# Attention scores computed per head pair as two 64-row matmul streams straight from the split Q/K buffer, replacing the DMA-stacked copies

A Trainium2 kernel in raw Bass, reviewed for correctness before it was run.

## The reference

~~~python
import numpy as np
import jax
import jax.numpy as jnp
def _softmax(x, axis=-1):
    return jax.nn.softmax(x, axis=axis)
def _gelu(x):
    return jax.nn.gelu(x, approximate=True)
def _silu(x):
    return jax.nn.silu(x)
def _sigmoid(x):
    return jax.nn.sigmoid(x)
def _layernorm(x, axis=-1, eps=1e-05):
    m = jnp.mean(x, axis=axis, keepdims=True)
    v = jnp.var(x, axis=axis, keepdims=True)
    return (x - m) / jnp.sqrt(v + eps)
def _scatter_add(tgt, idx, src, axis=0):
    return tgt.at[idx].add(src)
def _segment_sum(src, seg, n):
    return jax.ops.segment_sum(src, seg, n)
kernel_name = 'mk_xattn_ffn_d1_seqx_r4_b57ee9'
def setup_inputs(seed: int=0):
    np.random.seed(seed)
    _w = jnp.asarray
    def _rec_inputs():
        import jax
        import jax.numpy as jnp
        _rk = jax.random.key(seed)
        x = -0.0002928 + 1 * jax.random.normal(jax.random.fold_in(_rk, 1), (32, 256, 256), jnp.float32)
        _lenS = 256 - jax.random.randint(jax.random.fold_in(_rk, 7), (32,), 0, max(1, 256 // 4) + 1, jnp.int32)
        _lenS2 = 256 - jax.random.randint(jax.random.fold_in(_rk, 8), (32,), 0, max(1, 256 // 4) + 1, jnp.int32)
        _ctx_1024P = jax.random.normal(jax.random.fold_in(_rk, 11), (32, 16, 256), jnp.float32)
        _ctx_1024c = jax.random.dirichlet(jax.random.fold_in(_rk, 511), 0.3 * jnp.ones((16,), jnp.float32), (32, 256))
        _ctx_1024t = jnp.einsum('bsk,bkd->bsd', _ctx_1024c, _ctx_1024P)
        _ctx_1024t = _ctx_1024t * jax.lax.rsqrt(jnp.mean(jnp.square(_ctx_1024t)) + 1e-12) * 0.953939
        ctx_1024 = -1.39393e-06 + 0.999914 * (_ctx_1024t + 0.3 * jax.random.normal(jax.random.fold_in(_rk, 611), (32, 256, 256), jnp.float32))
        fside_Bx1xSxS2_0 = -4.48278e-06 + 1.00019 * jax.random.normal(jax.random.fold_in(_rk, 12), (32, 1, 256, 256), jnp.float32)
        return (x, ctx_1024, fside_Bx1xSxS2_0)
    x, ctx_1024, fside_Bx1xSxS2_0 = _rec_inputs()
    def _L0_xattn_setup():
        import jax, jax.numpy as jnp
        import numpy as np
        B, S, D_FF = (2, 512, 256)
        NUM_HEADS, D_KV = (16, 64)
        INNER = NUM_HEADS * D_KV
        key = jax.random.key(seed)
        ks = jax.random.split(key, 8)
        scale = 1.0 / np.sqrt(D_FF)
        return {'q': jax.random.normal(ks[0], (B, S, D_FF), jnp.float32), 'k': jax.random.normal(ks[1], (B, S, D_FF), jnp.float32), 'v': jax.random.normal(ks[2], (B, S, D_FF), jnp.float32), 'attn_mask': jax.random.normal(ks[3], (B, 1, S, S), jnp.float32), 'Wq': jax.random.normal(ks[4], (INNER, D_FF), jnp.float32) * scale, 'Wk': jax.random.normal(ks[5], (INNER, D_FF), jnp.float32) * scale, 'Wv': jax.random.normal(ks[6], (INNER, D_FF), jnp.float32) * scale, 'Wo': jax.random.normal(ks[7], (D_FF, INNER), jnp.float32) * scale, 'num_heads': NUM_HEADS}
    _L0_xattn_all = _L0_xattn_setup()
    _L0_xattn_in = {k: v for k, v in _L0_xattn_all.items() if k in ('Wq', 'Wk', 'Wv', 'Wo')}
    del _L0_xattn_all
    def _L0_ffn_setup():
        import jax, jax.numpy as jnp
        import numpy as np
        from jax import lax
        DIM = 256
        INTER = 128
        N_EXPERTS = 16
        TOPK = 4
        ROUTE_SCALE = 2.5
        VOCAB = 8000
        def _silu_and_mul(gu):
            gate, up = jnp.split(gu, 2, axis=-1)
            return jax.nn.silu(gate) * up
        key = jax.random.key(seed)
        ks = jax.random.split(key, 8)
        x = jax.random.normal(ks[0], (2, 128, DIM), dtype=jnp.float32)
        input_ids = jax.random.randint(ks[1], (2, 128), 0, VOCAB)
        s = 0.02
        gate_w = jax.random.normal(ks[2], (N_EXPERTS, DIM), dtype=jnp.float32) * s
        gate_b = jax.random.normal(ks[3], (N_EXPERTS,), dtype=jnp.float32) * s
        w13 = jax.random.normal(ks[4], (N_EXPERTS, 2 * INTER, DIM), dtype=jnp.float32) * s
        w2 = jax.random.normal(ks[5], (N_EXPERTS, DIM, INTER), dtype=jnp.float32) * s
        w13_s = jax.random.normal(ks[6], (2 * INTER, DIM), dtype=jnp.float32) * s
        w2_s = jax.random.normal(ks[7], (DIM, INTER), dtype=jnp.float32) * s
        return {'x': x, 'input_ids': input_ids, 'gate_w': gate_w, 'gate_b': gate_b, 'w13': w13, 'w2': w2, 'w13_s': w13_s, 'w2_s': w2_s}
    _L0_ffn_all = _L0_ffn_setup()
    _L0_ffn_in = {k: v for k, v in _L0_ffn_all.items() if k in ('input_ids', 'gate_w', 'gate_b', 'w13', 'w2', 'w13_s', 'w2_s')}
    del _L0_ffn_all
    return {'x': x, 'ctx_1024': ctx_1024, 'fside_Bx1xSxS2_0': fside_Bx1xSxS2_0, 'L0_xattn_Wq': _L0_xattn_in['Wq'], 'L0_xattn_Wk': _L0_xattn_in['Wk'], 'L0_xattn_Wv': _L0_xattn_in['Wv'], 'L0_xattn_Wo': _L0_xattn_in['Wo'], 'L0_ffn_input_ids': _L0_ffn_in['input_ids'], 'L0_ffn_gate_w': _L0_ffn_in['gate_w'], 'L0_ffn_gate_b': _L0_ffn_in['gate_b'], 'L0_ffn_w13': _L0_ffn_in['w13'], 'L0_ffn_w2': _L0_ffn_in['w2'], 'L0_ffn_w13_s': _L0_ffn_in['w13_s'], 'L0_ffn_w2_s': _L0_ffn_in['w2_s']}
def reference(x, ctx_1024, fside_Bx1xSxS2_0, L0_xattn_Wq, L0_xattn_Wk, L0_xattn_Wv, L0_xattn_Wo, L0_ffn_input_ids, L0_ffn_gate_w, L0_ffn_gate_b, L0_ffn_w13, L0_ffn_w2, L0_ffn_w13_s, L0_ffn_w2_s):
    import jax
    import jax.numpy as jnp
    def _L0_xattn_ref(q, k, v, attn_mask, Wq, Wk, Wv, Wo, num_heads):
        import jax, jax.numpy as jnp
        import numpy as np
        B, S, D_FF = (2, 512, 256)
        NUM_HEADS, D_KV = (16, 64)
        INNER = NUM_HEADS * D_KV
        b, s, _ = q.shape
        def proj_heads(x, W):
            y = jnp.einsum('bsd,ed->bse', x, W)
            return y.reshape(b, s, num_heads, -1).transpose(0, 2, 1, 3)
        qh = proj_heads(q, Wq)
        kh = proj_heads(k, Wk)
        vh = proj_heads(v, Wv)
        scores = jnp.einsum('bhqd,bhkd->bhqk', qh, kh) + attn_mask
        probs = jax.nn.softmax(scores, axis=-1)
        ctx = jnp.einsum('bhqk,bhkd->bhqd', probs, vh)
        ctx = ctx.transpose(0, 2, 1, 3).reshape(b, s, -1)
        return jnp.einsum('bse,de->bsd', ctx, Wo)
    def _L0_ffn_ref(x, input_ids, gate_w, gate_b, w13, w2, w13_s, w2_s):
        import jax, jax.numpy as jnp
        import numpy as np
        from jax import lax
        DIM = 256
        INTER = 128
        N_EXPERTS = 16
        TOPK = 4
        ROUTE_SCALE = 2.5
        VOCAB = 8000
        def _silu_and_mul(gu):
            gate, up = jnp.split(gu, 2, axis=-1)
            return jax.nn.silu(gate) * up
        B, S, D = x.shape
        xt = x.reshape(-1, D)
        T = xt.shape[0]
        scores = jax.nn.sigmoid(xt.astype(jnp.float32) @ gate_w.T)
        biased = scores + gate_b
        _, idx = lax.top_k(biased, TOPK)
        w = jnp.take_along_axis(scores, idx, axis=-1)
        w = w / jnp.sum(w, axis=-1, keepdims=True)
        w = w * ROUTE_SCALE
        comb = jnp.zeros((T, N_EXPERTS), jnp.float32)
        comb = comb.at[jnp.arange(T)[:, None], idx].add(w)
        comb = comb.astype(x.dtype)
        def expert_body(y, args):
            w13_e, w2_e, c_e = args
            h = _silu_and_mul(xt @ w13_e.T)
            return (y + c_e[:, None] * (h @ w2_e.T), None)
        y, _ = lax.scan(expert_body, jnp.zeros_like(xt), (w13, w2, comb.T))
        y = y + _silu_and_mul(xt @ w13_s.T) @ w2_s.T
        return y.astype(x.dtype).reshape(B, S, D)
    x = x + _L0_xattn_ref(_layernorm(x, axis=-1), ctx_1024, ctx_1024, fside_Bx1xSxS2_0, L0_xattn_Wq, L0_xattn_Wk, L0_xattn_Wv, L0_xattn_Wo, 16)
    x = x + _L0_ffn_ref(_layernorm(x, axis=-1), L0_ffn_input_ids, L0_ffn_gate_w, L0_ffn_gate_b, L0_ffn_w13, L0_ffn_w2, L0_ffn_w13_s, L0_ffn_w2_s)
    return x
_drawn_inputs = setup_inputs
def setup_inputs(seed=0):
    import zlib
    import numpy as np
    out = dict(_drawn_inputs(seed))
    spreads = {}
    factors = {'L0_ffn_gate_w': 8.0,
     'L0_ffn_gate_b': 8.0,
     'L0_ffn_w13': 8.0,
     'L0_ffn_w2': 8.0,
     'L0_ffn_w13_s': 8.0,
     'L0_ffn_w2_s': 8.0}
    for name, (base, spread) in spreads.items():
        noise = np.random.default_rng([zlib.crc32(name.encode()), seed]).standard_normal(out[name].shape)
        drawn = base * np.exp(spread * noise) if base else spread * noise
        out[name] = jnp.asarray(drawn.astype(out[name].dtype))
    for name, factor in factors.items():
        out[name] = (out[name] * factor).astype(out[name].dtype)
    return out
~~~

## The kernel before

This version passed the check below.

Parts that the change does not touch are left out, as marked.

~~~python
from contextlib import ExitStack
import concourse.bass as bass
from concourse import mybir
F32 = mybir.dt.float32
F32R = mybir.dt.float32r
U32 = mybir.dt.uint32
I32 = mybir.dt.int32
BF16 = mybir.dt.bfloat16
ALU = mybir.AluOpType
ACT = mybir.ActivationFunctionType
AXX = mybir.AxisListType.X
P = 128
EPS = 1e-5
TOPK = 4
ROUTE_SCALE = 2.5
BIG = 3.0e38
DMA = 16
N_EXPERTS = 16
ATTENTION_WIDTH = 1024
EXPERT_WIDTH = 128
BATCH_TOKENS = 256
BATCH_TILES = BATCH_TOKENS // P
GROUP_BATCHES = (26, 6)
GROUPS = len(GROUP_BATCHES)
GROUP_START = [sum(GROUP_BATCHES[:g]) for g in range(GROUPS + 1)]
EARLY = GROUP_START[-1] - 1
SET_BATCHES = 2
SET_TILES = SET_BATCHES * BATCH_TILES
SETS = GROUP_START[-1] // SET_BATCHES
GROUP_SETS = [n // SET_BATCHES for n in GROUP_BATCHES]
FIRST_SET = [start // SET_BATCHES for start in GROUP_START]
EARLY_SETS = SETS - 2
CLEAR_ROWS = 2 * P
# ... lines 34 to 38 left out
PAIRS_OF = [units_filled(FIRST_SET[g + 1] - 1) for g in range(GROUPS)]
TABLE_COLUMNS = [-(-2 * pairs // P) for pairs in PAIRS_OF]
ROUND_TO_TILE = float(P * 2 ** 23)
QUAD_TILES = 4
ROUND_DOWN_TILE = 1.5 * P * 2 ** 23
ROUND_DOWN_QUAD = 1.5 * QUAD_TILES * P * 2 ** 23
ROUND_DOWN_EXPERTS = 1.5 * N_EXPERTS * 2 ** 23
# ... lines 46 to 65 left out
def f32(ap):
    return ap.bitcast(F32)
def split_products(eng, out, left, right, first=True, last=True):
    eng.matmul(out, left[0], right[0], start=first, stop=False)
    eng.matmul(out, left[0], right[1], start=False, stop=False)
    return eng.matmul(out, left[1], right[0], start=False, stop=last)
class Shared:
    def __init__(self, ctx, nc, B, S, D, n_exp):
        def sb(name, shape, dt=F32):
            return ctx.enter_context(nc.sbuf_tensor(name, shape, dt))
        def sem(name):
            return ctx.enter_context(nc.semaphore(name))
# ... lines 78 to 114 left out
        self.sorted_rows = [nc.dram_tensor(f"sorted_rows{g}", [2 * PAIRS_OF[g] * P, D], F32, kind="Internal").ap()
                            for g in range(GROUPS)]
        self.xn_rows = nc.dram_tensor("xn_rows", [EARLY, S, D], F32, kind="Internal").ap()
# ... lines 118 to 132 left out
    def cleared_here(self, eng, s):
        eng.wait_ge(self.s_zero[s % 2], DMA * sum(self.clears_of(n) for n in range(s % 2, s + 1, 2)))
    def scattered_here(self, eng, b):
        g = sum(b >= start for start in GROUP_START[1:GROUPS])
        turns = (b - GROUP_START[g]) // 2 + 1
        eng.wait_ge(self.s_scat[g][b % 2], BATCH_TILES * TOPK * DMA * turns)
class Router:
    LEAD = N_EXPERTS // 2
    def __init__(self, ctx, nc, shared):
        def sb(what, shape, dt=F32):
            return ctx.enter_context(nc.sbuf_tensor("r_" + what, shape, dt))
        def sem(what):
            return ctx.enter_context(nc.semaphore("r_" + what))
# ... lines 146 to 170 left out
    LEADS = 4
# ... lines 172 to 178 left out
    SET_STEPS = 16
# ... lines 180 to 226 left out
    RANK_COLUMNS = (SET_TILES + 1) * N_EXPERTS
# ... lines 228 to 243 left out
    PLACE_STEPS = 23
# ... lines 245 to 342 left out
def emit_attention(nc, shared, block, ident_dram, gate_wT, gate_b, iota, x, ctxT, mask, wqT, wkT, wvT, woT, x2, w13_sT, w2_sT, w13T, w2T):
    B, S, D = x.shape
    INNER = wqT.shape[1]
    DH = 64
    H = INNER // DH
    NT = S // P
    NK = D // P
    NP = H // 2
    NE = INNER // P
    G = B * H
    EXP_LAG, T_LAG, PV_LAG, SUM_LAG = 1, 3, 4, 5
    E_RING, PT_RING, QK_RING = 5, 3, 3
    QK_LEAD = QK_RING - 1
    CM_STEP, CS_STEP = 1, 3
    BN_STEPS, AG_STEP, XN_STEPS, XT_STEP = (0, 2), 4, (6, 8), 9
    V_STEPS = (12 - H, 13 - H, 4, 5)
    WO_STEPS = (14, H, H + 6, H + 8)
    BN2_STEPS, AG2_STEP, XN2_STEP, XN_OUT_STEP, RT_STEP, LG_STEP, LT_STEP = (10, 11), 12, 13, 0, 2, 7, 8
    END_STEPS = 2
    router = shared.router
    SET_FROM = [(SET_BATCHES * s + SET_BATCHES + 1) * H + LT_STEP + 1 for s in range(SETS - 1)]
    RANK_STEP = 10
    RANKS_AT = [(SET_BATCHES * s + SET_BATCHES + 2) * H + RANK_STEP for s in range(EARLY_SETS)]
    CHOICE_AT = {10: (0,), 11: (1,), 13: (2, 3), 14: (4,), 15: (5, 6), 17: (7, 8), 19: (11,), 21: (9,), 22: (10,), 23: (12, 13), 24: (14, 15)}
    def choice_start(s):
        return (SET_BATCHES * s + SET_BATCHES + 1) * H
    PLACES = 2
# ... lines 370 to 373 left out
    SCATTER_STEPS = 1.9
# ... lines 375 to 384 left out
    shared.scattered_before = scattered
    assert len(scatter_at) == scattered * BATCH_TILES * TOPK and len(reload_at) == scattered and max(scatter_at) < G
    TABLE_AT = RANKS_AT[FIRST_SET[1] - 1] + 4 + (router.PLACE_STEPS - 1) // PLACES
    SHARED_STEP = G - H + V_STEPS[-1] + 3
    WEIGHTS_STEP = G - 4
    clear_after = [(s, n) for s in range(SETS) for n in range(units_filled(s) - shared.clears_of(s), units_filled(s))]
    FIRST_CLEAR = 3
    with ExitStack() as ctx:
        def sb(name, shape, dt=F32):
            return ctx.enter_context(nc.sbuf_tensor(name, shape, dt))
        def sem(name):
            return ctx.enter_context(nc.semaphore(name))
# ... lines 397 to 402 left out
        CW = NT * S
# ... lines 404 to 407 left out
        EC = CW // D
        chunks += [(woT[c * P:(c + EC) * P, :].rearrange("(k p) n -> p k n", p=P), [part[:, c:c + EC, :] for part in wo])
                   for c in range(0, NE, EC)]
        W_V, W_O = 3 * NK * INNER // CW, len(chunks)
        HALF = W_V // 2
        K_HERE, Q_HERE, V_HERE = ([half_at * HALF + NK * n for half_at in range(2)] for n in (1, 2, 3))
        LATER_STEPS, WO_FROM = 3, 5
# ... lines 415 to 422 left out
        s_x2out = shared.s_rows_out
        assert len(s_x2out) == x_in.size
        xn = shared.rows.tile(2)
        xnT = [pair_of(f"xnT{i}", [P, NK, S]) for i in range(2)]
        cT = [pair_of(f"cT{i}", [P, NK, S]) for i in range(2)]
        V = sb("V", [P, NT, NP, 4, DH], F32R)
        att = pair_of("att", [P, NE, S])
        att_sum = [sb(f"att_sum{i}", [P, S]) for i in range(2)]
        K_HI, Q_HI, K_LO, Q_LO = range(4)
        qk_sp = [sb(f"qk_sp{i}", [P, 4, S], F32R) for i in range(QK_RING)]
        qk_st = [sb(f"qk_st{i}", [P, 2, 3, S], F32R) for i in range(2)]
        s_qkst = [[sem(f"s_qkst{i}_{a}") for a in range(2)] for i in range(2)]
        s_qkz = sem("s_qkz")
        E = [sb(f"E{i}", [P, NT, S]) for i in range(E_RING)]
        PT = [pair_of(f"PT{i}", [P, NT, S]) for i in range(PT_RING)]
        ways = shared.rows.tiles[:2] + x_in.tiles[2:0:-1] + E + [c_in.tiles[1], m_in.tiles[1]]
        left_by = {11: 0, 12: 1, 13: 2, 14: 11, 15: 12}
        ways += [ways[first] for first in (0, 1, 2, 0, 1)]
        assert len(ways) == W_O and W_V == 12
        def staged(i):
            buf = ways[i][:, :, :]
# ... lines 444 to 455 left out
        COPIES = P // (2 * N_EXPERTS)
# ... lines 457 to 464 left out
        pj = [ctx.enter_context(nc.psum_tensor(f"pj{i}", [P, 512], F32)) for i in range(2)]
        pS = [ctx.enter_context(nc.psum_tensor(f"pS{i}", [P, NT, S], F32)) for i in range(2)]
        pT = [ctx.enter_context(nc.psum_tensor(f"pT{i}", [P, NT, S], F32)) for i in range(2)]
        pV = [ctx.enter_context(nc.psum_tensor(f"pV{i}", [P, 512], F32)) for i in range(2)]
        s_whi, s_wlo = sem("s_whi"), sem("s_wlo")
        s_olo, s_small, s_sum = sem("s_olo"), sem("s_small"), sem("s_sum")
        s_stage = shared.s_weights
        assert len(s_stage) == W_O
        s_const = sem("s_const")
        s_pj, s_hi, s_pjfree = sem("s_pj"), sem("s_hi"), sem("s_pjfree")
        s_S, s_T, s_PV = sem("s_S"), sem("s_T"), sem("s_PV")
        s_max, s_exp, s_rinv, s_norm = sem("s_max"), sem("s_exp"), sem("s_rinv"), sem("s_norm")
        s_pthi, s_ptlo, s_atthi, s_attlo = sem("s_pthi"), sem("s_ptlo"), sem("s_atthi"), sem("s_attlo")
        s_bn, s_agg, s_veps, s_rstd, s_xn = sem("s_bn"), sem("s_agg"), sem("s_veps"), sem("s_rstd"), sem("s_xn")
        s_chi, s_clo = sem("s_chi"), sem("s_clo")
        uses, number = {}, {}
        def use(step, what):
            number[what] = len(number)
            uses.setdefault(step, []).append(what)
        FIRST = -1
        for what in [("xT", 0)] + [(kind, pair) for kind in "kq" for pair in range(QK_LEAD)]:
            use(FIRST, what)
        for g in range(G - H + WO_STEPS[-1] + 1):
            b, h = divmod(g, H)
            if g < G and g // 2 + QK_LEAD < G // 2:
                use(g, ("kq"[g % 2], g // 2 + QK_LEAD))
            for part, at in enumerate(WO_STEPS):
                n, late = divmod(g - at, H)
                if late == 0 and 0 <= n < B:
                    use(g, ("wo", n, part))
# ... lines 495 to 503 left out
            if g in RANKS_AT:
                use(g, ("rk", RANKS_AT.index(g)))
            for part, at in enumerate(V_STEPS):
                n, late = divmod(g - at, H)
                if late == 0 and n < B and (n or at >= 0):
                    use(g, ("v", n, part))
# ... lines 510 to 523 left out
        WO_LAST = 2 * NT - 1
        assert len(V_STEPS) == 2 * NT == len(WO_STEPS)
        def qk_buf(pair):
            return pair % QK_RING
        def half(a):
            return slice(a * DH, (a + 1) * DH)
        def stacked_here(eng, pair, a):
            eng.wait_ge(s_qkst[pair % 2][a], 2 * DMA * (pair // 2 + 1))
        shared.finished = [(s_pj, len(number)), (shared.s_warm, 1), (router.s_weight, SETS - 1), (s_attlo, G // 2)]
        @block.sync
        def _(sp):
            def load_x(n):
                if n < B:
                    if n >= x_in.size:
                        sp.wait_ge(s_x2out[n % x_in.size], DMA * (n // x_in.size))
                        sp.wait_ge(s_xn2, NT * (min(n - x_in.size, EARLY - 1) + 1))
                    sp.dma_start(x_in.tile(n)[:, :, :], x[n].rearrange("(p t) d -> p t d", p=P)).then_inc(x_in.sem(n), DMA)
            def load_context(n):
                if n < B:
                    if n >= c_in.size:
                        sp.wait_ge(s_clo, n - c_in.size + 1)
                    elif n:
                        sp.wait_ge(s_wlo, ways.index(c_in.tile(n)) + 1)
                    sp.dma_start(c_in.tile(n)[:, :, :], ctxT[n].rearrange("(p k) s -> p k s", p=P)).then_inc(c_in.sem(n), DMA)
            def load_mask(n):
                if n < B:
                    if n >= 2:
                        sp.wait_ge(s_max, H * (n - 1))
                    elif n:
                        sp.wait_ge(s_wlo, ways.index(m_in.tile(n)) + 1)
                    sp.dma_start(m_in.tile(n)[:, :, :], mask[n, 0].rearrange("(p t) s -> p t s", p=P)).then_inc(m_in.sem(n), DMA)
            def load_weights(i):
                if i in left_by:
                    first = left_by[i]
                    if first < W_V:
                        sp.wait_ge(s_wlo, first + 1)
                    else:
                        sp.wait_ge(s_olo, first - W_V + 1)
                sp.dma_start(staged(i), chunks[i][0]).then_inc(s_stage[i], DMA)
            def stack(pair):
                src, to = qk_sp[qk_buf(pair)], qk_st[pair % 2]
                sp.wait_ge(s_pjfree, number[("q", pair)] + 1)
                if pair == 0:
                    sp.wait_ge(s_qkz, 4)
                for a in range(2):
                    if pair >= 2:
                        sp.wait_ge(s_S, 2 * (pair - 2) + a + 1)
                    sp.dma_start(f32(to[half(a), a, :, :]), f32(src[half(a), K_HI:Q_LO, :])).then_inc(s_qkst[pair % 2][a], DMA)
                    sp.dma_start(f32(to[half(1 - a), a, 0:2, :]), f32(src[half(a), K_HI:Q_LO + 1:Q_LO, :])).then_inc(
                        s_qkst[pair % 2][a], DMA)
            def store(b):
                sp.wait_ge(s_pjfree, number[("wo", b, WO_LAST)] + 1)
                sp.dma_start(x2[b].rearrange("(p t) d -> p t d", p=P), x_in.tile(b)[:, :, :]).then_inc(
                    s_x2out[b % x_in.size], DMA)
            def clear_sorted(s, n):
                if s == n == 0:
                    sp.wait_ge(s_qkz, 4)
                if s >= 2 and n == units_filled(s) - shared.clears_of(s):
                    shared.cleared_here(sp, s - 2)
                to = shared.sorted_rows[group_of(s)].rearrange("(c p r) d -> c p r d", p=DH, r=CLEAR_ROWS // DH)
                zeros = f32(qk_st[0][half(1), 0, K_LO, :])
                sp.dma_start(to[n], zeros.unsqueeze(1).broadcast_to([DH, CLEAR_ROWS // DH, D])).then_inc(shared.s_zero[s % 2], DMA)
            def store_normed(b):
                sp.wait_ge(s_xn2, NT * (b + 1))
                sp.dma_start(shared.xn_rows[b].rearrange("(p t) d -> p t d", p=P), xn2[b % 2][:, :, :]).then_inc(
                    shared.s_xnout[b % 2], DMA)
            def load_normed(b):
                sp.wait_ge(shared.s_xnout[b % 2], DMA * (b // 2 + 1))
                if b >= sv.size:
                    shared.scattered_here(sp, b - sv.size)
                sp.dma_start(sv.tile(b)[:, :, :], shared.xn_rows[b].rearrange("(p t) d -> p t d", p=P)).then_inc(sv.sem(b), DMA)
            load_x(0)
            load_context(0)
            sp.dma_start(ident[:, :], ident_dram).then_inc(shared.s_ident, DMA)
            for i in range(Q_HERE[0]):
                load_weights(i)
            load_mask(0)
            for i in range(Q_HERE[0], W_V):
                load_weights(i)
            for pair in range(QK_LEAD):
                stack(pair)
            sp.wait_ge(s_wlo, ways.index(x_in.tile(1)) + 1)
            load_x(1)
            for i in range(W_V, W_V + 2):
                load_weights(i)
            sp.dma_start(shared.gate[:, :, :], gate_wT.rearrange("(k p) e -> p k e", p=P)).then_inc(shared.s_gate, DMA)
            sp.dma_start(shared.gate_b[:, :], gate_b.partition_broadcast(P)).then_inc(shared.s_gate, DMA)
            sp.dma_start(shared.iota[:, :], iota).then_inc(shared.s_gate, DMA)
            for g in steps:
                b, h = divmod(g, H)
                for what in uses.get(g, ()):
                    if what[0] == "q":
                        stack(what[1])
                        if 0 <= what[1] - FIRST_CLEAR < len(clear_after):
                            clear_sorted(*clear_after[what[1] - FIRST_CLEAR])
                if LATER_STEPS <= g < LATER_STEPS + 2:
                    load_weights(W_O - 2 + g - LATER_STEPS)
                if g == WO_FROM + W_O - W_V:
                    sp.wait_ge(s_olo, W_O - W_V)
                    load_x(2)
                if h == XN_OUT_STEP and 0 <= b - 2 < EARLY:
# ... lines 625 to 627 left out
                if g == SHARED_STEP - 6:
                    sp.wait_ge(s_clo, B)
                    for m, source in ((0, w13_sT.rearrange("(k p) n -> p k n", p=P)), (1, w2_sT)):
                        to = c_in.tiles[m][:, 0, :] if m else c_in.tiles[m][:, :, :]
                        sp.dma_start(to, source).then_inc(shared.s_sw, DMA)
                    sp.wait_ge(s_pj, number[("xT", B - 1)] + 1)
                    sp.dma_start(xn[:, :, :], shared.xn_rows[0].rearrange("(p t) d -> p t d", p=P)).then_inc(shared.s_first_rows, DMA)
# ... lines 635 to 646 left out
                    store(b - 1)
                    load_x(b + 2)
        @block.gpsimd
        def _(pool):
            pool.memset(mhalf[:, :], -0.5).then_inc(s_const, 1)
            pool.wait_ge(s_const, 1)
            for i in range(2):
                for a in range(2):
                    pool.memset(f32(qk_st[i][half(1 - a), a, K_LO, :]), 0.0).then_inc(s_qkz, 1)
            pool.wait_ge(s_qkz, 4)
            pool.memset(shared.ones[:, :], 1.0).then_inc(s_ones, 1)
            pool.wait_ge(s_ones, 1)
            pool.iota(rowcol[:, :], [[1, P]], base=0, channel_multiplier=-1,
                      allow_small_or_imprecise_dtypes=True).then_inc(s_iota, 1)
            pool.iota(shared.tile_at[:, :], [[P * P, max(TABLE_COLUMNS)]], base=0, channel_multiplier=P,
                      allow_small_or_imprecise_dtypes=True).then_inc(s_iota, 1)
            router.clear_leads(pool)
            pool.wait_ge(router.s_lead, router.LEADS)
            def split_context(b):
# ... lines 666 to 669 left out
                pool.tensor_copy(hi[:, :, :], c_in.tile(b)[:, :, :]).then_inc(s_chi, 1)
                pool.wait_ge(s_chi, b + 1)
                pool.tensor_tensor(lo[:, :, :], c_in.tile(b)[:, :, :], f32(hi[:, :, :]), ALU.subtract).then_inc(s_clo, 1)
# ... lines 673 to 686 left out
            def apply_norm2(b):
# ... lines 688 to 691 left out
                for t in range(NT):
                    pool.tensor_scalar(xn2[b % 2][:, t, :], x_in.tile(b)[:, t, :], mv2[:, t, 0:1], rstd2[:, t:t + 1],
                                       ALU.subtract, ALU.mult).then_inc(s_xn2, 1)
            def scatter(b, t, j):
# ... lines 696 to 701 left out
                pool.indirect_dma_start(
                    out=shared.sorted_rows[g], out_offset=bass.IndirectOffsetOnAxis(ap=shared.slot[:, b * NT + t, j:j + 1], axis=0),
                    in_=sv.tile(b)[:, t, :], in_offset=None).then_inc(shared.s_scat[g][b % 2], DMA)
            inverse_std(0)
            split_context(0)
            for g in range(G):
                b, h = divmod(g, H)
                if wo_weight(g) is not None:
                    i = wo_weight(g)
# ... lines 711 to 730 left out
                for s, k in place_at.get(g, ()):
                    if k == 0:
                        pool.wait_ge(s_pjfree, number[("rk", s)] + 1)
                    router.place(pool, router.placing, s, k)
                if g in scatter_at:
# ... lines 736 to 739 left out
        def _(pe):
            def bank(what):
                n = number[what]
                if n >= 2:
                    pe.wait_ge(s_pjfree, n - 1)
                return pj[n % 2]
            def fill(what):
# ... lines 747 to 760 left out
                elif kind == "lg":
                    if n == 0:
                        pe.wait_ge(s_gatelo, 1)
                    pe.wait_ge(s_pjfree, number[("rT", n)] + 1)
                    for k in range(NK):
                        for part in range(2):
                            last = pe.matmul(ps[:, 0:S], gate[:, k, :, :].rearrange("p c n -> p (c n)"), xrT[part][:, k, :],
                                             start=k + part == 0, stop=k == NK - 1 and part == 1)
                elif kind == "lt":
                    pe.wait_ge(s_pjfree, number[("lg", min((n + 1) * SET_BATCHES, EARLY) - 1)] + 1)
                    last = pe.transpose(ps[:, 0:P], lgT[:, :], ident[:, :])
                elif kind == "rk":
                    last = router.ranks(pe, n, ps)
                elif kind == "v":
                    pe.wait_ge(s_clo, n + 1)
                    half_at, t = divmod(what[2], NT)
                    if n == 0 and t == 0:
                        pe.wait_ge(s_wlo, V_HERE[half_at])
# ... lines 779 to 782 left out
                elif kind == "q":
                    b, j = divmod(n, NP)
                    if b == 0 and j % (NP // 2) == 0:
                        pe.wait_ge(s_wlo, Q_HERE[2 * j // NP])
                    pe.wait_ge(s_pjfree, number[("xT", b)] + 1)
                    for k in range(NK):
                        last = split_products(
                            pe, ps[:, 0:S], [w[:, k, j * P:(j + 1) * P] for w in wq],
                            [a[:, k, :] for a in xnT[b % 2]], k == 0, k == NK - 1)
                elif kind == "k":
                    b, j = divmod(n, NP)
                    if b == 0 and j % (NP // 2) == 0:
                        pe.wait_ge(s_wlo, K_HERE[2 * j // NP])
# ... lines 796 to 800 left out
                else:
                    if n == 0:
                        pe.wait_ge(s_olo, W_O - W_V)
                    half_at, t = divmod(what[2], NT)
                    first, end = half_at * NE // 2, (half_at + 1) * NE // 2
                    for k in range(first, end):
                        pe.wait_ge(s_attlo, n * NP + k + 1)
                        last = split_products(pe, ps[:, 0:D], [a[:, k, t * P:(t + 1) * P] for a in att],
                                              [w[:, k, :] for w in wo], k == first, k == end - 1)
                last.then_inc(s_pj, 1)
            def scores(g):
                pair, a = divmod(g, 2)
                plain, stacked = qk_sp[qk_buf(pair)], qk_st[pair % 2]
                stacked_here(pe, pair, a)
                if g >= 2:
                    pe.wait_ge(s_max, g - 1)
                for t in range(NT):
                    at = slice(t * P, (t + 1) * P)
                    pe.matmul(pS[g % 2][:, t, :], stacked[:, a, Q_HI, at], stacked[:, a, K_HI, :], start=True, stop=False)
                    last = pe.matmul(pS[g % 2][:, t, :], plain[:, Q_HI, at], stacked[:, a, K_LO, :], start=False, stop=True)
                last.then_inc(s_S, 1)
            def transpose_probs(g):
                pe.wait_ge(s_norm, g + 1)
                if g >= 2:
                    pe.wait_ge(s_ptlo, g - 1)
                e = E[g % E_RING]
# ... lines 827 to 830 left out
            def values(g):
                pair, a = divmod(g, 2)
                b, j = divmod(pair, NP)
                pe.wait_ge(s_ptlo, g + 1)
                if a == 0 and j % (NP // 2) == 0:
                    pe.wait_ge(s_pjfree, number[("v", b, NT - 1 if j == 0 else 2 * NT - 1)] + 1)
                if g >= 2:
                    pe.wait_ge(s_sum, g - 1)
# ... lines 839 to 841 left out
                                         PT[g % PT_RING][part][:, k, :], start=k + part == 0, stop=k == NT - 1 and part == 1)
                last.then_inc(s_PV, 1)
            pe.wait_ge(shared.s_ident, DMA)
            for what in uses[FIRST]:
                fill(what)
            for g in steps:
                if 0 <= g < G:
                    scores(g)
                todo = uses.get(g, ())
                for what in todo[:1]:
                    fill(what)
                if 0 <= g - T_LAG < G:
                    transpose_probs(g - T_LAG)
                for what in todo[1:2]:
# ... lines 856 to 861 left out
        def _(act):
# ... lines 863 to 865 left out
            def hi_part(what):
# ... lines 867 to 879 left out
                elif kind == "v":
                    half_at, t = divmod(what[2], NT)
                    if n and t == 0:
                        act.wait_ge(s_PV, (n - 1) * H + (half_at + 1) * H // 2)
                    j = half_at * NP // 2
                    last = act.activation(V[:, t, j:j + NP // 2, 0:4:3, :],
                                          ps[:, :].rearrange("p (j a d) -> p j a d", a=2, d=DH), ACT.Copy)
                else:
                    if n >= QK_RING:
                        act.wait_ge(s_S, 2 * (n - QK_RING + 1))
                    last = act.activation(qk_sp[qk_buf(n)][:, K_HI if kind == "k" else Q_HI, :], ps[:, 0:S], ACT.Copy)
                last.then_inc(s_hi, 1)
            start_up(weight_hi, hi_part)
            for g in steps:
                for i in later_weights(g):
                    weight_hi(i)
# ... lines 896 to 898 left out
                if 0 <= n < G:
                    act.wait_ge(s_max, n + 1)
                    if n >= E_RING:
                        act.wait_ge(s_rinv, n - E_RING + 1)
# ... lines 903 to 908 left out
                if 0 <= n < G:
                    pair, a = divmod(n, 2)
                    act.wait_ge(s_PV, n + 1)
                    if pair >= 2:
                        act.wait_ge(s_attlo, pair - 1)
                    act.activation(att_sum[pair % 2][half(a), :], pV[n % 2][half(1 - a), 0:S], ACT.Copy).then_inc(s_small, 1)
                todo = uses.get(g, ())
                for what in todo[:1]:
# ... lines 917 to 925 left out
                if 0 <= n < G and n % 2:
                    pair = n // 2
                    b, j = divmod(pair, NP)
                    act.wait_ge(s_sum, n + 1)
                    if b and j % (NP // 2) == 0:
                        act.wait_ge(s_pj, number[("wo", b - 1, NT - 1 if j == 0 else WO_LAST)] + 1)
                    act.activation(att[0][:, j, :], att_sum[pair % 2][:, :], ACT.Copy).then_inc(s_atthi, 1)
                if g == H:
                    act.wait_ge(shared.s_gate, 3 * DMA)
                    act.activation(gate[:, :, :, 0:N_EXPERTS], shared.gate[:, :, :].unsqueeze(2).broadcast_to([P, NK, COPIES, N_EXPERTS]),
                                   ACT.Copy).then_inc(s_gatehi, 1)
                if g == SHARED_STEP:
# ... lines 938 to 942 left out
                if g in SET_FROM:
                    t = SET_FROM.index(g)
                    act.wait_ge(s_pjfree, number[("lt", t)] + 1)
                    router.exponentials(act, t)
            act.activation(shared.warm[:, :], shared.gate_b[:, 0:1], ACT.Silu).then_inc(shared.s_warm, 1)
        @block.vector
        def _(dve):
            his = [0]
            def statistics(b, t):
                if t == 0:
                    x_in.wait(dve, b)
                dve.bn_stats(st6[:, t, :], x_in.tile(b)[:, t, :]).then_inc(s_bn, 1)
# ... lines 955 to 959 left out
            def apply_norm(b, t):
# ... lines 961 to 964 left out
                dve.tensor_scalar(xn[:, t, :], x_in.tile(b)[:, t, :], mv[:, t, 0:1], rstd[:, t:t + 1],
                                  ALU.subtract, ALU.mult).then_inc(s_xn, 1)
            def statistics2(b, t):
                dve.wait_ge(s_pjfree, number[("wo", b, NT + t)] + 1)
                if b and t == 0:
                    dve.wait_ge(s_xn2, NT * b)
                dve.bn_stats(st62[:, t, :], x_in.tile(b)[:, t, :]).then_inc(s_bn2, 1)
# ... lines 972 to 976 left out
            def lo_part(what):
                kind, n = what[0], what[1]
                ps = pj[number[what] % 2]
                if kind == "lg":
                    dve.wait_ge(s_pj, number[what] + 1)
                    turn, at = divmod(n, SET_BATCHES)
                    if at == 0 and turn:
                        dve.wait_ge(s_pj, number[("lt", turn - 1)] + 1)
                    for t in range(NT):
                        mine = slice((at * NT + t) * 2 * N_EXPERTS, (at * NT + t + 1) * 2 * N_EXPERTS)
                        last = dve.tensor_copy(lgT[mine, :], ps[mine, t * P:(t + 1) * P])
                    last.then_inc(s_pjfree, 1)
                    return
                if kind == "lt":
                    dve.wait_ge(s_pj, number[what] + 1)
                    tiles = min(SET_BATCHES, EARLY - n * SET_BATCHES) * NT
                    dve.reduce_sum(router.sc[n % 2][:, 0:tiles, :],
                                   ps[:, 0:tiles * 2 * N_EXPERTS].rearrange("p (t i e) -> p t e i", t=tiles, i=2), AXX).then_inc(s_pjfree, 1)
                    return
                if kind == "rk":
                    dve.wait_ge(s_pj, number[what] + 1)
                    router.keep_ranks(dve, n, ps).then_inc(s_pjfree, 1)
                    return
                if kind == "wo":
                    dve.wait_ge(s_pj, number[what] + 1)
                    half_at, t = divmod(what[2], NT)
                    if half_at:
                        dve.wait_ge(s_pjfree, number[("wo", n, t)] + 1)
                    xt = x_in.tile(n)[:, t, :]
                    last = dve.tensor_tensor(xt, ps[:, 0:D], xt, ALU.add)
                    last.then_inc(s_pjfree, 1)
                    return
                his[0] += 1
# ... lines 1010 to 1016 left out
                elif kind == "v":
                    half_at, t = divmod(what[2], NT)
                    j = half_at * NP // 2
                    hi, lo = (V[:, t, j:j + NP // 2, at, :] for at in (slice(0, 4, 3), slice(1, 3)))
                    last = dve.tensor_tensor(lo, ps[:, :].rearrange("p (j a d) -> p j a d", a=2, d=DH), f32(hi), ALU.subtract)
                else:
                    plain = qk_sp[qk_buf(n)]
                    hi, lo = (K_HI, K_LO) if kind == "k" else (Q_HI, Q_LO)
                    last = dve.tensor_tensor(plain[:, lo, :], ps[:, 0:S], f32(plain[:, hi, :]), ALU.subtract)
                last.then_inc(s_pjfree, 1)
            def inverse_sums(g):
                r = g % E_RING
# ... lines 1029 to 1040 left out
                apply_norm(0, t)
            start_up(weight_lo, lo_part)
            for g in steps:
                b, h = divmod(g, H)
                if 0 <= g < G:
                    r = g % E_RING
                    dve.wait_ge(s_S, g + 1)
                    if g < E_RING:
                        dve.wait_ge(s_wlo, ways.index(E[g]) + 1)
                    if h == 0:
                        m_in.wait(dve, b)
                    if g >= E_RING:
                        dve.wait_ge(s_T, g - E_RING + 1)
                    for t in range(NT):
                        last = dve.tensor_tensor_reduce(
                            out=E[r][:, t, :], in0=pS[g % 2][:, t, :], in1=m_in.tile(b)[:, t, :], scale=-1.0,
                            scalar=BIG, op0=ALU.add, op1=ALU.min, accum_out=negmax[:, r, t:t + 1])
                    last.then_inc(s_max, 1)
                if 0 <= g - EXP_LAG < G:
                    inverse_sums(g - EXP_LAG)
                n = g - SUM_LAG
                if 0 <= n < G:
                    pair, a = divmod(n, 2)
                    dve.wait_ge(s_small, n + 1)
                    dve.tensor_tensor(att_sum[pair % 2][half(a), :], pV[n % 2][half(a), 0:S],
                                      att_sum[pair % 2][half(a), :], ALU.add).then_inc(s_sum, 1)
                todo = uses.get(g, ())
                for what in todo[:1]:
# ... lines 1069 to 1090 left out
                if g == H:
                    dve.wait_ge(s_gatehi, 1)
                    for k in range(NK):
                        last = dve.tensor_tensor(gate[:, k, :, N_EXPERTS:2 * N_EXPERTS],
                                                 shared.gate[:, k, :].unsqueeze(1).broadcast_to([P, COPIES, N_EXPERTS]),
                                                 f32(gate[:, k, :, 0:N_EXPERTS]), ALU.subtract)
                    last.then_inc(s_gatelo, 1)
# ... lines 1098 to 1115 left out
def emit_experts(nc, shared, block, x2, w13T, w2T, out):
    B, S, D = x2.shape
    N_EXP = w13T.shape[0]
    INTER = w2T.shape[1]
    NT, NK = S // P, D // P
    H1 = 2 * INTER
    LAST = B - 1
    router = shared.router
    assert B == GROUP_START[-1] and N_EXP == N_EXPERTS and S == BATCH_TOKENS and EARLY == LAST
    PARKED, LATE_AT = [0, 1, 2, LAST], 5
# ... lines 1126 to 1129 left out
    ENDING = 5
    waiting = [b for b in range(B) if b not in PARKED]
    for g in range(GROUPS):
        for k in range(PAIRS_OF[g]):
            units.append(("sorted", g, k))
            while len(waiting) > ENDING and first_c[g] + k + 1 >= sorted_before(waiting[0] // SET_BATCHES) + 4 * (waiting[0] % SET_BATCHES) + 2:
                units.append(("dense", waiting.pop(0)))
    units += [("dense", b) for b in waiting]
    units.insert(LATE_AT, ("dense", LAST))
    assert count_of("dense", units) == B
    U = len(units)
    at_dense = {u[1]: i for i, u in enumerate(units) if u[0] == "dense"}
    at_sorted = {first_c[u[1]] + u[2]: i for i, u in enumerate(units) if u[0] == "sorted"}
    in_turn = [u[1] for u in units if u[0] == "dense"]
    turn_of = {b: m for m, b in enumerate(in_turn)}
    before_last = [b for b in in_turn if b != LAST]
    CHOOSE_AT = LATE_AT + 1
    LATE_RANKS = {SETS - 2: 0, SETS - 1: CHOOSE_AT + 9}
    LATE_PLACES = 4
    LATE_STEPS = -(-router.PLACE_STEPS // LATE_PLACES)
    TABLE_AT = LATE_RANKS[SETS - 1] + LATE_STEPS + 1
    scattered = shared.scattered_before
    BATCH_STEPS, SCATTER_FROM = 4, 10
# ... lines 1153 to 1161 left out
    COMBINE = 4
    TILE_STEPS, LAST_STEPS, LANDED = 2.0, 1.2, 7
# ... lines 1164 to 1172 left out
    gather_at = {}
    for n, step in enumerate(gather_of):
        gather_at.setdefault(step, []).append(n)
    PARK, SUM = "park", "sum"
# ... lines 1177 to 1192 left out
    NACC = 7
    STEPS = range(-6, max(stores_at) + 1)
# ... lines 1195 to 1201 left out
    SET = SETS - 1
# ... lines 1203 to 1216 left out
    with ExitStack() as ctx:
        def sb(name, shape, dt=F32):
            return ctx.enter_context(nc.sbuf_tensor(name, shape, dt))
        def sem(name):
            return ctx.enter_context(nc.semaphore(name))
# ... lines 1222 to 1224 left out
        expert_rows = [nc.dram_tensor(f"expert_rows{g}", [2 * PAIRS_OF[g] * P, D], F32, kind="Internal").ap()
# ... lines 1226 to 1230 left out
        x_ln = [shared.rows.tile(2), sb("x_ln3", [P, NT, D])] + [shared.rows.tile(n) for n in range(2)]
        NLN = len(x_ln)
# ... lines 1233 to 1247 left out
        NXG = 3
# ... lines 1249 to 1252 left out
        NXT, NGA = len(xT), len(gate_act)
        hT = [pair_of(f"ehT{n}", [P, NT, P]) for n in range(2)] + [shared.hidden_third]
        NHT = len(hT)
        NYS = 3
        YS_BLOCK = 4
# ... lines 1258 to 1260 left out
        NCB = 4
# ... lines 1262 to 1269 left out
        pT = [ctx.enter_context(nc.psum_tensor(f"epT{n}", [P, NK, S], F32)) for n in range(2)]
        pG = [ctx.enter_context(nc.psum_tensor(f"epG{n}", [P, NT, H1], F32)) for n in range(2)]
        pH = ctx.enter_context(nc.psum_tensor("epH", [P, 512], F32))
        pY = [ctx.enter_context(nc.psum_tensor(f"epY{n}", [P, NT, D], F32)) for n in range(2)]
        pR = ctx.enter_context(nc.psum_tensor("epR", [P, 512], F32))
# ... lines 1275 to 1277 left out
        VARIANCE, INVERSE, SHIFT, NORMED = 1, 2, 3, 4
# ... lines 1279 to 1418 left out
        def _(pool):
# ... lines 1420 to 1448 left out
            def gather(n, j):
                s = n // SET_TILES
                g = group_of(s)
                if j == 0:
                    if n % SET_TILES == 0:
                        for r in range(NYS):
                            stored = [q for q in range(sorted_before(s) // 2) if q % NYS == r]
                            pool.wait_ge(s_yst[r], DMA * len(stored))
                    if n == 0:
                        pool.wait_ge(s_w13lo, N_EXP)
# ... lines 1459 to 1579 left out
        def _(act):
            ATTENTION_INPUT_FROM = 6
# ... lines 1582 to 1647 left out
        def _(dve):
# ... lines 1649 to 1685 left out
            def add_shared(i):
# ... lines 1687 to 1691 left out
                to = acc[acc_of[use]]
                dve.tensor_tensor(to[:, :, :], pY[w % 2][:, :, :], to[:, :, :], ALU.add).then_inc(s_yde, 1)
            def combine(n, part):
                b, t = divmod(n, NT)
# ... lines 1696 to 1757 left out
def program(nc, ins, out):
    B, S, D = ins["x"].shape
    n_exp = ins["gate_wT"].shape[1]
    x2 = nc.dram_tensor("x_plus_attention", [B, S, D], F32, kind="Internal").ap()
    comb = nc.dram_tensor("combination_weights", [B, n_exp, S], F32, kind="Internal").ap()
# ... lines 1763 to 1767 left out
def kernel(**inputs):
# ... lines 1769 to 1786 left out
    ins = {n: nc.dram_tensor(f"in_{n}", a.shape, mybir.dt.from_np(a.dtype), kind="ExternalInput").ap()
           for n, a in arrays.items()}
    out = nc.dram_tensor("out", arrays["x"].shape, F32, kind="ExternalOutput").ap()
# ... lines 1790 to 1793 left out
~~~

## The change

The change drops the stacked Q/K operands that the sync engine assembled by DMA for each head. It computes the scores of both heads of a pair directly from `qk_sp`. Each head contracts over its own 64 partitions with the three split products hi·hi, hi·lo and lo·hi, and the two heads alternate between two PSUM banks so that the two row halves of the array can run together. `s_S` now counts pairs, its waiters are rescaled, and a small dedicated `zeros` tile supplies the DRAM clears that used to read a zeroed corner of the stacked buffer.

~~~diff
--- before.py
+++ after.py
@@ -429,11 +429,10 @@
         att = pair_of("att", [P, NE, S])
         att_sum = [sb(f"att_sum{i}", [P, S]) for i in range(2)]
         K_HI, Q_HI, K_LO, Q_LO = range(4)
         qk_sp = [sb(f"qk_sp{i}", [P, 4, S], F32R) for i in range(QK_RING)]
-        qk_st = [sb(f"qk_st{i}", [P, 2, 3, S], F32R) for i in range(2)]
-        s_qkst = [[sem(f"s_qkst{i}_{a}") for a in range(2)] for i in range(2)]
-        s_qkz = sem("s_qkz")
+        zeros = sb("zeros", [DH, D])
+        s_zeros = sem("s_zeros")
         E = [sb(f"E{i}", [P, NT, S]) for i in range(E_RING)]
         PT = [pair_of(f"PT{i}", [P, NT, S]) for i in range(PT_RING)]
         ways = shared.rows.tiles[:2] + x_in.tiles[2:0:-1] + E + [c_in.tiles[1], m_in.tiles[1]]
         left_by = {11: 0, 12: 1, 13: 2, 14: 11, 15: 12}
@@ -526,10 +525,8 @@
         def qk_buf(pair):
             return pair % QK_RING
         def half(a):
             return slice(a * DH, (a + 1) * DH)
-        def stacked_here(eng, pair, a):
-            eng.wait_ge(s_qkst[pair % 2][a], 2 * DMA * (pair // 2 + 1))
         shared.finished = [(s_pj, len(number)), (shared.s_warm, 1), (router.s_weight, SETS - 1), (s_attlo, G // 2)]
         @block.sync
         def _(sp):
             def load_x(n):
@@ -559,31 +556,19 @@
                         sp.wait_ge(s_wlo, first + 1)
                     else:
                         sp.wait_ge(s_olo, first - W_V + 1)
                 sp.dma_start(staged(i), chunks[i][0]).then_inc(s_stage[i], DMA)
-            def stack(pair):
-                src, to = qk_sp[qk_buf(pair)], qk_st[pair % 2]
-                sp.wait_ge(s_pjfree, number[("q", pair)] + 1)
-                if pair == 0:
-                    sp.wait_ge(s_qkz, 4)
-                for a in range(2):
-                    if pair >= 2:
-                        sp.wait_ge(s_S, 2 * (pair - 2) + a + 1)
-                    sp.dma_start(f32(to[half(a), a, :, :]), f32(src[half(a), K_HI:Q_LO, :])).then_inc(s_qkst[pair % 2][a], DMA)
-                    sp.dma_start(f32(to[half(1 - a), a, 0:2, :]), f32(src[half(a), K_HI:Q_LO + 1:Q_LO, :])).then_inc(
-                        s_qkst[pair % 2][a], DMA)
             def store(b):
                 sp.wait_ge(s_pjfree, number[("wo", b, WO_LAST)] + 1)
                 sp.dma_start(x2[b].rearrange("(p t) d -> p t d", p=P), x_in.tile(b)[:, :, :]).then_inc(
                     s_x2out[b % x_in.size], DMA)
             def clear_sorted(s, n):
                 if s == n == 0:
-                    sp.wait_ge(s_qkz, 4)
+                    sp.wait_ge(s_zeros, 1)
                 if s >= 2 and n == units_filled(s) - shared.clears_of(s):
                     shared.cleared_here(sp, s - 2)
                 to = shared.sorted_rows[group_of(s)].rearrange("(c p r) d -> c p r d", p=DH, r=CLEAR_ROWS // DH)
-                zeros = f32(qk_st[0][half(1), 0, K_LO, :])
-                sp.dma_start(to[n], zeros.unsqueeze(1).broadcast_to([DH, CLEAR_ROWS // DH, D])).then_inc(shared.s_zero[s % 2], DMA)
+                sp.dma_start(to[n], zeros[:, :].unsqueeze(1).broadcast_to([DH, CLEAR_ROWS // DH, D])).then_inc(shared.s_zero[s % 2], DMA)
             def store_normed(b):
                 sp.wait_ge(s_xn2, NT * (b + 1))
                 sp.dma_start(shared.xn_rows[b].rearrange("(p t) d -> p t d", p=P), xn2[b % 2][:, :, :]).then_inc(
                     shared.s_xnout[b % 2], DMA)
@@ -599,10 +584,8 @@
                 load_weights(i)
             load_mask(0)
             for i in range(Q_HERE[0], W_V):
                 load_weights(i)
-            for pair in range(QK_LEAD):
-                stack(pair)
             sp.wait_ge(s_wlo, ways.index(x_in.tile(1)) + 1)
             load_x(1)
             for i in range(W_V, W_V + 2):
                 load_weights(i)
@@ -611,12 +594,11 @@
             sp.dma_start(shared.iota[:, :], iota).then_inc(shared.s_gate, DMA)
             for g in steps:
                 b, h = divmod(g, H)
                 for what in uses.get(g, ()):
-                    if what[0] == "q":
-                        stack(what[1])
-                        if 0 <= what[1] - FIRST_CLEAR < len(clear_after):
-                            clear_sorted(*clear_after[what[1] - FIRST_CLEAR])
+                    if what[0] == "q" and 0 <= what[1] - FIRST_CLEAR < len(clear_after):
+                        sp.wait_ge(s_pjfree, number[what] + 1)
+                        clear_sorted(*clear_after[what[1] - FIRST_CLEAR])
                 if LATER_STEPS <= g < LATER_STEPS + 2:
                     load_weights(W_O - 2 + g - LATER_STEPS)
                 if g == WO_FROM + W_O - W_V:
                     sp.wait_ge(s_olo, W_O - W_V)
@@ -649,12 +631,10 @@
         @block.gpsimd
         def _(pool):
             pool.memset(mhalf[:, :], -0.5).then_inc(s_const, 1)
             pool.wait_ge(s_const, 1)
-            for i in range(2):
-                for a in range(2):
-                    pool.memset(f32(qk_st[i][half(1 - a), a, K_LO, :]), 0.0).then_inc(s_qkz, 1)
-            pool.wait_ge(s_qkz, 4)
+            pool.memset(zeros[:, :], 0.0).then_inc(s_zeros, 1)
+            pool.wait_ge(s_zeros, 1)
             pool.memset(shared.ones[:, :], 1.0).then_inc(s_ones, 1)
             pool.wait_ge(s_ones, 1)
             pool.iota(rowcol[:, :], [[1, P]], base=0, channel_multiplier=-1,
                       allow_small_or_imprecise_dtypes=True).then_inc(s_iota, 1)
@@ -807,18 +787,19 @@
                         pe.wait_ge(s_attlo, n * NP + k + 1)
                         last = split_products(pe, ps[:, 0:D], [a[:, k, t * P:(t + 1) * P] for a in att],
                                               [w[:, k, :] for w in wo], k == first, k == end - 1)
                 last.then_inc(s_pj, 1)
-            def scores(g):
-                pair, a = divmod(g, 2)
-                plain, stacked = qk_sp[qk_buf(pair)], qk_st[pair % 2]
-                stacked_here(pe, pair, a)
-                if g >= 2:
-                    pe.wait_ge(s_max, g - 1)
+            def scores(pair):
+                plain = qk_sp[qk_buf(pair)]
+                pe.wait_ge(s_pjfree, number[("q", pair)] + 1)
+                if pair:
+                    pe.wait_ge(s_max, 2 * pair)
                 for t in range(NT):
                     at = slice(t * P, (t + 1) * P)
-                    pe.matmul(pS[g % 2][:, t, :], stacked[:, a, Q_HI, at], stacked[:, a, K_HI, :], start=True, stop=False)
-                    last = pe.matmul(pS[g % 2][:, t, :], plain[:, Q_HI, at], stacked[:, a, K_LO, :], start=False, stop=True)
+                    for n, (q_part, k_part) in enumerate(((Q_HI, K_HI), (Q_HI, K_LO), (Q_LO, K_HI))):
+                        for a in range(2):
+                            last = pe.matmul(pS[a][:, t, :], plain[half(a), q_part, at], plain[half(a), k_part, :],
+                                             start=n == 0, stop=n == 2)
                 last.then_inc(s_S, 1)
             def transpose_probs(g):
                 pe.wait_ge(s_norm, g + 1)
                 if g >= 2:
@@ -844,10 +825,10 @@
             pe.wait_ge(shared.s_ident, DMA)
             for what in uses[FIRST]:
                 fill(what)
             for g in steps:
-                if 0 <= g < G:
-                    scores(g)
+                if 0 <= g < G and g % 2 == 0:
+                    scores(g // 2)
                 todo = uses.get(g, ())
                 for what in todo[:1]:
                     fill(what)
                 if 0 <= g - T_LAG < G:
@@ -885,9 +866,9 @@
                     last = act.activation(V[:, t, j:j + NP // 2, 0:4:3, :],
                                           ps[:, :].rearrange("p (j a d) -> p j a d", a=2, d=DH), ACT.Copy)
                 else:
                     if n >= QK_RING:
-                        act.wait_ge(s_S, 2 * (n - QK_RING + 1))
+                        act.wait_ge(s_S, n - QK_RING + 1)
                     last = act.activation(qk_sp[qk_buf(n)][:, K_HI if kind == "k" else Q_HI, :], ps[:, 0:S], ACT.Copy)
                 last.then_inc(s_hi, 1)
             start_up(weight_hi, hi_part)
             for g in steps:
@@ -1043,9 +1024,9 @@
             for g in steps:
                 b, h = divmod(g, H)
                 if 0 <= g < G:
                     r = g % E_RING
-                    dve.wait_ge(s_S, g + 1)
+                    dve.wait_ge(s_S, g // 2 + 1)
                     if g < E_RING:
                         dve.wait_ge(s_wlo, ways.index(E[g]) + 1)
                     if h == 0:
                         m_in.wait(dve, b)
~~~

## The check

The check is the build for the chip, then a run in the instruction-level simulator with its race detector on. The run must end, and the outputs must be finite and agree with the reference within bounds. The ways it can end:

A. it passes
B. a data race: two accesses to the same memory (SBUF, PSUM or DRAM) that nothing orders, a PSUM bank conflict among them
C. a semaphore race: a wait that different increments can meet, or an increment or clear that is not ordered with a wait and can change what the wait sees
D. deadlock or hang: instructions wait on each other for ever, whether the build finds the cycle, the simulator stops, or the run times out
E. NaN or inf turns up in an output or on the way
F. wrong values: finite, but they differ from the reference by more than the check allows
G. a read of memory that was never written or still holds another tile's data, or an access out of bounds
H. the build refuses the kernel: no space, an operand or instruction that the hardware rules do not allow, or a check of the builder such as low-precision accumulation
I. the chip stops the program with an error

## The review, before the run

**Arithmetic.** The old stacked operand held [Qhi; Qlo] against [Khi; Khi], plus Qhi against [Klo; 0]. The new loop `((Q_HI, K_HI), (Q_HI, K_LO), (Q_LO, K_HI))` sums the same three products. Partition half `a` of pair j is head 2j+a, and DVE reads `pS[g % 2]`, which is `pS[a]` for g = 2·pair + a. Shapes are lhsT [64,128], rhs [64,256], out [128,256].

**PSUM.** `pS[i]` is 2·256·4 = 2 KiB, exactly one bank. The two row tiles write different banks, as the Trainium skill's PSUM page requires of row tiles that may overlap. `start=n == 0` clears the written-bits of the whole bank. For t=1 this happens only after all three t=0 products for that bank, and data is kept. Safe.

**pS reuse.** Pair p overwrites both banks after `pe.wait_ge(s_max, 2 * pair)`, which means heads 0..2p−1 have been read. DVE reads head g after `s_S >= g // 2 + 1`, so g=511 needs 256 and there are 256 increments. Safe.

**qk_sp writes before reads.** `k` is numbered before `q` for each pair, both in the start-up list and in the even/odd steps. So `s_pjfree >= number[("q", pair)] + 1` covers both low parts. It covers the high parts too, since DVE subtracts the high part to form each low part.

**qk_sp reuse.** Pair n overwrites pair n−3's slot. ACT waits `s_S >= n - QK_RING + 1` = n−2, so pairs 0..n−3 are done. DVE's low write follows ACT's high write.

**Deadlock.** PE at even step g now needs DVE's maximum of head g−1, one head tighter than before. That instruction opens DVE step g−1. It needs DVE steps up to g−2, whose fills PE issued by step g−2, and `s_T >= g-5`, whose last transpose (head g−6) PE issued at step g−3. ACT's `s_S` wait at step g asks for g//2 pairs, all issued by PE step g−2 or earlier. No cycle. At start-up, `scores(0)` needs only fills from the FIRST list.

**Zeros.** Pool memsets `zeros` and increments `s_zeros`. SP waits for 1 at the first clear, (0,0). The [64,256] tile broadcast to [64,4,256] matches `to[n]`. The local `zeros` was removed, so the closure finds the new tile.

**SP pacing.** `stack` made SP wait for every q. Now it waits only while clears remain. The visible DMAs that reuse a buffer have guards, among them: `load_context` on `s_clo`, `load_mask` on `s_max`, `load_x` on `s_x2out` and `s_xn2`, weights on `s_wlo` or `s_olo`, and `first_rows` on `s_pj`. The `s_zero` parity scheme keeps its `cleared_here(sp, s - 2)` wait. An omitted SP line near `WEIGHTS_STEP = G - 4` could have leaned on `stack(255)` at step G−5, but the visible style argues against it.

**Memory handoff: the place that deserves the least trust.** Attention buffers are released and the expert buffers may reuse their addresses. Both functions receive the same `block`, and `shared.finished` carries the visible part of the ordering. Removing 12 KiB of `qk_st` and adding 1 KiB moves E, PT and anything allocated after them down by 11 KiB.

PE's last use closes E and PT. ACT's users are closed by `s_warm`. DMA reads of `zeros`, and of `xn2` if it is local, are not in that list. However, `zeros` starts where `qk_st[0]` started. The old clear source lay only 2 KiB further on, in the other 64 partitions, and that version passed.

**Builder rules.** All operands are float32r in a tile that ACT and DVE write as float32r. Start partitions 0 and 64 are legal row tiles, and the output starts at partition 0. Space and semaphore count both shrink. A leftover use of a removed name in unseen code would fail the build, but every visible use is gone.

**Numerics.** The products are unchanged and only the accumulation order differs.

Chances: A 68%, B 13%, C 2%, D 4%, E 1%, F 3%, G 2%, H 6%, I 1%.

Forecast: A

## The result

The version passed the check. It also gave the right result on a Trainium2 chip.

## Why

The simulator pass and the correct chip result establish that the version works. The explanation below comes from the lines shown. No run with one of them altered is shown, so every slip described here is not run.

**The sum itself.** The loop `for n, (q_part, k_part) in enumerate(((Q_HI, K_HI), (Q_HI, K_LO), (Q_LO, K_HI)))` forms the three products that the stacked operands formed. `plain[half(a), ...]` takes both operands from the same 64 partitions, and those partitions hold head 2·pair + a. DVE reads `pS[g % 2]`, which is the bank PE wrote as `pS[a]`.

**Accumulation in one bank.** Each `pS` bank holds two tiles of 256 fp32 columns, 2 KiB in all. `start=n == 0` clears the written-bits of the whole bank over the quadrants written, as the Trainium skill's PSUM page states. Because `t` is the outer loop, tile t=0 has received all three products before tile t=1 starts. If `n` were outermost, the t=1 start would clear t=0's bits after its first product. On the chip the next product would then overwrite, and hi·hi would be lost without an error.

**Two row tiles at once.** Heads a=0 and a=1 sit in different row halves of the array and may overlap in time. They write `pS[0]` and `pS[1]`, which are separate banks. Each bank is only ever written from one row half by these matmuls. Putting both heads in one bank would have invited a collision.

**Bank reuse.** Both banks are now overwritten together, so PE waits with `pe.wait_ge(s_max, 2 * pair)`. This covers heads 0 to 2·pair−1, including the last reader of bank 1. Keeping the old count, which is 2·pair−1 at an even step, would have let PE write bank 1 while DVE might still be reading head 2·pair−1.

**Rescaled semaphore.** `s_S` rises once per pair, 256 times. DVE's `dve.wait_ge(s_S, g // 2 + 1)` asks for at most 256. Had it stayed `g + 1`, head 1 would need a second increment from `scores(1)`. In PE's order that follows `pe.wait_ge(s_max, 2 * pair)` with pair 1, which needs DVE's maximum of head 1. DVE would wait for PE and PE for DVE.

**Operand buffer.** PE's new `pe.wait_ge(s_pjfree, number[("q", pair)] + 1)` covers the low parts of both k and q, since k is numbered first. It covers the high parts too, because DVE subtracts them. In the other direction, ACT waits `act.wait_ge(s_S, n - QK_RING + 1)`. For n=3 that is 1, meaning pair 0, the previous holder of slot 0, is finished. One less would no longer cover that pair by this wait. The fill that ACT copies is issued by PE after that pair's scores, so the order would then rest on PE finishing its matmuls in program order.

**Tighter pacing.** At even step g PE now needs the maximum of head g−1. That operation opens DVE step g−1. Its `s_T` wait asks for heads up to g−6, whose transposes PE issued by step g−3, and the fills of DVE's earlier steps were issued by PE step g−2. No visible cycle exists.

**Zeros.** Pool's memset increments `s_zeros`, and SP waits for it before the first clear. The [64, 256] tile is broadcast to [64, 4, 256], the shape of `to[n]`.

**Not settled.** The left-out lines hold parts of SP's step loop and of the handoff to the expert phase. The passing check reported no race there, but which wait closes the DMA reads of `zeros` before that memory is used again cannot be read from the lines shown. Nothing shown says whether the change is faster.

## On a chip

The check counts a PSUM bank conflict as a failure, but nothing shown says whether the simulator models two row tiles of one engine that overlap in time. On silicon, the Trainium skill's PSUM page says, such a collision raises an error or gives silently wrong sums. Here the separate banks in the code avoid that case, and the run on a Trainium2 chip gave the right result.

## The review in hindsight

The forecast was right. The deciding steps were the counts on the three changed waits: "so g=511 needs 256 and there are 256 increments", "which means heads 0..2p−1 have been read", and "n−2, so pairs 0..n−3 are done". With the bank check, "For t=1 this happens only after all three t=0 products for that bank", they close the places where this rewrite could most easily have gone wrong.

The deadlock paragraph was also useful: it noticed that the new `s_max` wait is one head tighter and walked it back to transposes and fills already issued by PE.

The largest remaining doubt, 13% on a data race, rested on the memory handoff, where no overlapping pair of accesses was named. The argument that closed it was partly by analogy: the old clear source lay nearby and passed. It also assumes that buffers are laid out in allocation order. The passing check bears out the conclusion but not that particular reasoning.

## What to carry to other kernels

When a semaphore changes from one increment per item to one per group, recompute every waiter in both directions: the reader's count, the producer's reuse count and the total. When one step now overwrites two banks together, its wait must cover the last reader of both. When matmuls from different row halves may run together, give each half its own PSUM bank, and finish one accumulation group before the next start in that bank.
